# A change to a kernel

A Trainium2 kernel in Tile for eight cores. Each change is traced through the code before it is run; then its result is given, and at the end why.

## The inputs

From the reference program:

~~~python
kernel_name = 'mk_cond_resid_d2_seqx_r4_b4075b'
~~~

The reference program's inputs, by name, type and shape, before any split over the cores:

~~~text
x: bfloat16 [64, 64, 256]
cond_1024: bfloat16 [64, 256]
L0_cond_weight: bfloat16 [512, 512]
L0_cond_bias: bfloat16 [512]
L1_cond_gate_w: bfloat16 [768, 4]
L1_cond_gate_b: bfloat16 [4]
L1_cond_time_w: bfloat16 [256, 8]
L1_cond_time_b: bfloat16 [8]
L1_cond_ew1: bfloat16 [4, 256, 1024]
L1_cond_eb1: bfloat16 [4, 1024]
L1_cond_ew2: bfloat16 [4, 1024, 256]
L1_cond_eb2: bfloat16 [4, 256]
L1_cond_sw1: bfloat16 [256, 1024]
L1_cond_sb1: bfloat16 [1024]
L1_cond_sw2: bfloat16 [1024, 256]
L1_cond_sb2: bfloat16 [256]
~~~

## The kernel

This version passes the check below.

~~~python
import numpy as np
from contextlib import ExitStack
import concourse.bass as bass
from concourse import mybir
from concourse.libnrt import PhysicalAddress
from concourse.replica_groups import get_dma_mask_from_physical, logical_to_physical_core_id
BF = mybir.dt.bfloat16
F32 = mybir.dt.float32
ALU = mybir.AluOpType
ACT = mybir.ActivationFunctionType
ENG = mybir.EngineType
AX = mybir.AxisListType
TB = 8
T = 64
U = 256
E = 4
HEAD = 21
GROUPS = [(0, 8), (8, 21), (21, 32), (32, 42), (42, 50), (50, 57), (57, 64)]
WINDOW = 610.0
MM = 27.0
BLOCKS = [(0, 16), (16, 32), (32, 48), (48, 64)]
def live(g):
    t0, t1 = GROUPS[g]
    drop = (2,) if t1 <= HEAD else (1,) if t0 >= HEAD and t1 <= 2 * HEAD else ()
    return [e for e in (0, 1, 3, 2) if e not in drop]
def input_shard_spec():
    ax = ("core_a", "core_b", "hbm")
    return {"x": (ax, None, None), "cond_1024": (ax, None)}
def kernel(tc, ins, outs):
    nc = tc.nc
    out = outs[0]
    ng = len(GROUPS)
    with ExitStack() as es:
        cp = es.enter_context(tc.sbuf_pool(name="const", bufs=1))
        wk = es.enter_context(tc.sbuf_pool(name="work", bufs=2))
        x = ins["x"]
        xtok = cp.tile([128, 4, U], BF, name="xtok")
        w0 = cp.tile([128, 4, 512], BF, name="w0")
        w0d = ins["L0_cond_weight"][:, :].rearrange("(k p) n -> p k n", p=128)
        h0 = cp.tile([TB, U], BF, name="h0")
        brow = cp.tile([128, 512], BF, name="brow")
        rows = cp.tile([128, 128], BF, name="rows")
        def load_x(g, eng):
            eng.dma_start(out=xtok[:, g, :], in_=x[:, 16 * g:16 * g + 16, :].rearrange("b t u -> t b u"))
        nc.sync.dma_start(out=w0[:, 2:4, :], in_=w0d[:, 2:4, :])
        nc.scalar.dma_start(out=w0[:, 0:2, :], in_=w0d[:, 0:2, :])
        load_x(0, nc.sync)
        nc.scalar.dma_start(out=h0[:], in_=ins["cond_1024"][:, :])
        nc.vector.memset(brow[:], 0.0)
        nc.vector.memset(brow[0:1, 0:256], 1.0)
        nc.scalar.dma_start(out=brow[1:2, :], in_=ins["L0_cond_bias"][None, :])
        nc.scalar.preload_act_table_set("gelu_apprx_tanh_and_others")
        ident = cp.tile([128, 128], BF, name="ident")
        warm = cp.tile([128, 512], BF, name="warm")
        nc.gpsimd.memset(warm[:], 0.0)
        nc.gpsimd.memset(ident[:], 1.0)
        nc.gpsimd.affine_select(out=ident[:], in_=ident[:], compare_op=ALU.is_equal, fill=0.0, base=0,
                                pattern=[[-1, 128]], channel_multiplier=1)
        ones = cp.tile([128, 128], BF, name="ones")
        nc.gpsimd.memset(ones[:], 1.0)
        D0 = [[cp.tile([128, 8, 4], F32, name=f"d0_{q}{i}") for i in range(2)] for q in range(2)]
        for q in range(2):
            for i in range(2):
                nc.gpsimd.memset(D0[q][i][:, :, 0], 0.0)
                nc.gpsimd.memset(D0[q][i][:, :, 1], -1.0)
                nc.gpsimd.memset(D0[q][i][:, :, 3], 1.0)
        for g in range(1, 4):
            load_x(g, nc.sync)
        nc.vector.memset(rows[:], 0.0)
        nc.sync.dma_start(out=rows[0:32, :], in_=ins["L1_cond_eb1"][:, :].rearrange("e (c p) -> (e c) p", p=128))
        nc.sync.dma_start(out=rows[32:40, :], in_=ins["L1_cond_sb1"][:].rearrange("(c p) -> c p", p=128))
        nc.sync.dma_start(out=rows[40:48, :], in_=ins["L1_cond_eb2"][:, :].rearrange("e (c p) -> (e c) p", p=128))
        nc.sync.dma_start(out=rows[48:50, :], in_=ins["L1_cond_sb2"][:].rearrange("(c p) -> c p", p=128))
        w1 = [cp.tile([128, 2, 1024], BF, name=f"w1_{e}") for e in range(5)]
        w2 = [cp.tile([128, 8, U], BF, name=f"w2_{e}") for e in range(5)]
        for e in (4, 0, 1, 3, 2):
            a, b = (ins["L1_cond_sw1"][:, :], ins["L1_cond_sw2"][:, :]) if e == 4 else (ins["L1_cond_ew1"][e, :, :], ins["L1_cond_ew2"][e, :, :])
            nc.sync.dma_start(out=w1[e][:], in_=a.rearrange("(k p) n -> p k n", p=128))
            nc.sync.dma_start(out=w2[e][:], in_=b.rearrange("(k p) n -> p k n", p=128))
        rx = [cp.tile([64, 16, U], BF, name=f"rx{b}") for b in range(4)]
        for b in range(4):
            nc.sync.dma_start(out=rx[b][:], in_=warm[0:64, None, 0:U].to_broadcast([64, 16, U]))
        gw = cp.tile([128, 6, E], BF, name="gw")
        nc.gpsimd.dma_start(out=gw[:], in_=ins["L1_cond_gate_w"][:, :].rearrange("(a p) e -> p a e", p=128))
        tw = cp.tile([128, 2, 8], BF, name="tw")
        nc.gpsimd.dma_start(out=tw[:], in_=ins["L1_cond_time_w"][:, :].rearrange("(k p) e -> p k e", p=128))
        gb = cp.tile([TB, 12], BF, name="gb")
        nc.gpsimd.dma_start(out=gb[:, 0:4], in_=ins["L1_cond_gate_b"][None, :].broadcast_to([TB, 4]))
        nc.gpsimd.dma_start(out=gb[:, 4:12], in_=ins["L1_cond_time_b"][None, :].broadcast_to([TB, 8]))
        GT = cp.tile([128, 4, 2, E], BF, name="GT")
        gs = cp.tile([128, 6, E], F32, name="gs")
        nc.gpsimd.tensor_scalar(out=gs[:, 0:2, :], in0=gw[:, 0:2, :], scalar1=1.0 / 64, scalar2=None, op0=ALU.mult)
        nc.gpsimd.tensor_scalar(out=gs[:, 2:6, :], in0=gw[:, 2:6, :], scalar1=1.0 / 43, scalar2=None, op0=ALU.mult)
        nc.gpsimd.tensor_tensor(out=GT[:, 0], in0=gs[:, 0:2, :], in1=gs[:, 2:4, :], op=ALU.add)
        nc.gpsimd.tensor_tensor(out=GT[:, 1], in0=gs[:, 0:2, :], in1=gs[:, 4:6, :], op=ALU.add)
        nc.gpsimd.tensor_tensor(out=gs[:, 0:2, :], in0=gs[:, 0:2, :], in1=gs[:, 2:4, :], op=ALU.add)
        nc.gpsimd.tensor_tensor(out=GT[:, 2], in0=gs[:, 0:2, :], in1=gs[:, 4:6, :], op=ALU.add)
        nc.gpsimd.tensor_scalar(out=GT[:, 3], in0=GT[:, 2], scalar1=0.5, scalar2=None, op0=ALU.mult)
        xT = cp.tile([128, 2, T * TB], BF, name="xT")
        hT0 = cp.tile([128, 2, TB], BF, name="hT0")
        H0 = cp.tile([128, 2, TB], BF, name="H0")
        rowsT = cp.tile([128, 50], F32, name="rowsT")
        D1 = [cp.tile([128, 16, 4], F32, name=f"d1_{i}") for i in range(2)]
        hist = cp.tile([128, T, 16, 4], BF, name="hist")
        x1T = cp.tile([128, 2, T * TB], BF, name="x1T")
        base = cp.tile([128, 2, T * TB], BF, name="base")
        ysb = [cp.tile([128, 2, T * TB], BF, name=f"y{e}") for e in range(E)]
        prod = [cp.tile([128, 2, T * TB], BF, name=f"pr{e}") for e in range(E)]
        mine = [cp.tile([128, U], BF, name=f"mine{b}") for b in range(4)]
        S = cp.tile([128, 5, 16], BF, name="S")
        nc.gpsimd.memset(prod[2][:, :, 0:HEAD * TB], 0.0)
        nc.gpsimd.memset(prod[1][:, :, HEAD * TB:2 * HEAD * TB], 0.0)
        pR = es.enter_context(tc.psum_pool(name="pR", bufs=1))
        ps = es.enter_context(tc.psum_pool(name="ps", bufs=2))
        R = [[pR.tile([128, T, TB], F32, name=f"R{j}{q}") for q in range(2)] for j in range(2)]
        act_q, dve_q, pe_q = [], [], []
        clock = [0]
        held = {"l1": 0, "l2": 0, "hb": 0}
        def xpose(g, cut):
            p = ps.tile([128, 2, 128], BF, name="l2")
            held["l2"] += 1
            for k in range(2):
                nc.tensor.transpose(p[:, k, :], xtok[:, g, k * 128:(k + 1) * 128], ident[:])
            def copy(c0, c1):
                nc.vector.tensor_copy(xT[:, :, g * 128 + c0:g * 128 + c1], p[:, :, c0:c1])
                if c1 == 128:
                    held["l2"] -= 1
                    have[g] = clock[0]
            for c0, c1 in zip((0,) + cut, cut + (128,)):
                dve_q.append((200.0, lambda c0=c0, c1=c1: copy(c0, c1)))
        def pre(j, q, t0, t1, first):
            o = R[j][q][:, t0:t1, :]
            col = slice(j * 256 + q * 128, j * 256 + q * 128 + 128)
            res = []
            for i, (lhsT, rhs) in enumerate(((w0[:, 0, col], xT[:, 0, t0 * TB:t1 * TB]), (w0[:, 1, col], xT[:, 1, t0 * TB:t1 * TB]),
                                             (brow[:, col], ones[:, 0:(t1 - t0) * TB]))):
                res.append(((t1 - t0) * TB / 2.4 + 3, lambda: have.get(t0 // 16, 99) < clock[0],
                            lambda i=i, lhsT=lhsT, rhs=rhs: nc.tensor.matmul(o, lhsT=lhsT, rhs=rhs, start=first and i == 0, stop=False, skip_group_check=True)))
            return res
        have = {}
        always = lambda: True
        free = lambda slot: lambda: held[slot] < 2
        wp = ps.tile([128, 512], F32, name="l1")
        def keep_warm(n):
            for _ in range(n):
                nc.tensor.matmul(wp[:], lhsT=warm[:, 0:128], rhs=warm[:], start=True, stop=True)
        with tc.manual_schedule(engines={ENG.PE, ENG.DVE}):
            keep_warm(8)
            nc.vector.tensor_scalar(out=w0[:, 2:4, :], in0=w0[:, 2:4, :], scalar1=0.5, scalar2=None, op0=ALU.mult)
            xpose(0, (32,))
            p = ps.tile([128, 2, TB], BF, name="l2")
            for k in range(2):
                nc.tensor.transpose(p[:, k, :], h0[:, k * 128:(k + 1) * 128], ident[0:TB, 0:TB])
            dve_q.pop(0)[1]()
            nc.vector.tensor_scalar(out=H0[:], in0=p[:], scalar1=2.0, scalar2=None, op0=ALU.mult)
            nc.vector.tensor_copy(D1[0][:, :, 1:3], p[:].rearrange("p k b -> p (k b)")[:, :, None].to_broadcast([128, 16, 2]))
            dve_q.append((80.0, lambda: nc.vector.tensor_copy(hT0[:], p[:])))
            hflat = hT0[:].rearrange("p k b -> p (k b)")
            for q in range(2):
                for j in range(2):
                    for _, _, go in pre(j, q, 0, 4, True):
                        go()
        def ffn(g):
            t0, t1 = GROUPS[g]
            s = slice(t0 * TB, t1 * TB)
            n = (t1 - t0) * TB
            cpb = 4
            mm = n / 2.4 + 5.0
            blocks = [b for b, (u0, u1) in enumerate(BLOCKS) if u0 < t1 and t0 < u1]
            hs, p1, p2, done = {}, {}, {}, {}
            on_dve = lambda c: c < cpb and t1 < T
            def bias(e, c):
                def go():
                    if c % cpb and on_dve(c):
                        return
                    if c % cpb == 0:
                        held["l1"] += 1
                        p1[e] = ps.tile([128, cpb, n], F32, name="l1")
                    if c == 0:
                        hs[e] = wk.tile([128, 8, 104], BF, name="hs", bufs=4)
                        done[e] = []
                    if on_dve(c):
                        return
                    r0 = e * 8 + c
                    nc.tensor.matmul(p1[e][:, c % cpb:c % cpb + 2, :], lhsT=rows[:], rhs=ident[:, r0:r0 + 2, None].to_broadcast([128, 2, n]),
                                     start=(c % cpb == 0), stop=False, skip_group_check=True)
                return (0.0 if on_dve(c) else n / 1.2 + 4.0, free("l1") if c % cpb == 0 else always, go)
            def l1(e, c, k):
                def go():
                    nc.tensor.matmul(p1[e][:, c % cpb, :], lhsT=w1[e][:, k, c * 128:c * 128 + 128], rhs=x1T[:, k, s],
                                     start=(on_dve(c) and c % cpb == 0 and k == 0), stop=(k == 1), skip_group_check=True)
                    if c % cpb == cpb - 1 and k == 1:
                        pt = p1[e]
                        o = hs[e][:, c + 1 - cpb:c + 1, 0:n]
                        def gelu(src, slot):
                            held[slot] -= 1
                            nc.scalar.activation(out=o, in_=src, func=ACT.Gelu_apprx_tanh)
                            done[e].append(clock[0])
                        def add():
                            r0 = e * 8 + c + 1 - cpb
                            hb = wk.tile([128, cpb, 104], F32, name="hb", bufs=3)
                            held["l1"] -= 1
                            held["hb"] += 1
                            nc.vector.tensor_tensor(out=hb[:, :, 0:n], in0=pt[:], in1=rowsT[:, r0:r0 + cpb, None].to_broadcast([128, cpb, n]), op=ALU.add)
                            act_q.append((cpb * n / 1.2 + 52.0, lambda: gelu(hb[:, :, 0:n], "hb")))
                        if on_dve(c):
                            dve_q.append((cpb * n / 0.96 + 65.0, add))
                        else:
                            act_q.append((cpb * n / 1.2 + 52.0, lambda: gelu(pt[:], "l1")))
                return (mm, always, go)
            def l2(e, m, c):
                def ready():
                    return c > 0 or (len(done.get(e, ())) == 8 // cpb and done[e][-1] < clock[0] and (m == 1 or held["l2"] < 2))
                def go():
                    if m == 0 and c == 0:
                        held["l2"] += 1
                        p2[e] = ps.tile([128, 2, n], F32, name="l2")
                    pt = p2[e]
                    nc.tensor.matmul(pt[:, m, :], lhsT=w2[e][:, c, m * 128:m * 128 + 128], rhs=hs[e][:, c, 0:n], start=(c == 0), stop=(c == 7))
                    if m == 1 and c == 7:
                        def evac():
                            held["l2"] -= 1
                            for b in blocks:
                                todo[b] -= 1
                            if e == 4:
                                for k in range(2):
                                    nc.vector.scalar_tensor_tensor(out=base[:, k, s], in0=pt[:, k, :], scalar=rowsT[:, 48 + k:49 + k], in1=x1T[:, k, s],
                                                                   op0=ALU.add, op1=ALU.add)
                            else:
                                nc.vector.tensor_tensor(out=ysb[e][:, :, s], in0=pt[:], in1=rowsT[:, 40 + 2 * e:42 + 2 * e, None].to_broadcast([128, 2, n]), op=ALU.add)
                        dve_q.append(((2 * n if e == 4 else 2 * n) / 0.96 + (130.0 if e == 4 else 65.0), evac))
                return (mm, ready, go)
            order = [4] + live(g)
            res = []
            for i in range(len(order) + 1):
                if i < len(order):
                    for c0 in range(0, 8, cpb):
                        res += [bias(order[i], c) for c in range(c0, c0 + cpb, 2)]
                        res += [l1(order[i], c, k) for c in range(c0, c0 + cpb) for k in range(2)]
                if i > 0:
                    res += [l2(order[i - 1], m, c) for m in range(2) for c in range(8)]
            return res
        todo = [sum(1 + len(live(g)) for g, (t0, t1) in enumerate(GROUPS) if u0 < t1 and t0 < u1) for u0, u1 in BLOCKS]
        def run_pe(budget):
            while pe_q and budget >= 0.6 * pe_q[0][0] and pe_q[0][1]():
                cost, _, go = pe_q.pop(0)
                go()
                budget -= cost
            return budget
        def run_q(q, n_ready, budget):
            while q and n_ready > 0 and budget > 0:
                if q[0][0] > budget + 60:
                    break
                cost, go = q.pop(0)
                go()
                n_ready -= 1
                budget -= cost
        def x1_of(g):
            s = slice(*GROUPS[g])
            for k in range(2):
                v = lambda a: a[:, k, GROUPS[g][0] * TB:GROUPS[g][1] * TB].rearrange("p (t b) -> p t b", b=TB)
                nc.vector.scalar_tensor_tensor(out=v(x1T), in0=hist[:, s, k * TB:(k + 1) * TB, 3], scalar=0.5, in1=v(xT), op0=ALU.mult, op1=ALU.add)
        def region_sum(i, a, t0, t1):
            with nc.allow_low_precision(reason="fp32 sums, rounded once as matmul operands"):
                nc.vector.reduce_sum(S[:, i, :].rearrange("p (k b) -> p k b", b=TB), a[:, :, t0 * TB:t1 * TB].rearrange("p k (t b) -> p k b t", b=TB), axis=AX.X)
        def last_sum():
            with nc.allow_low_precision(reason="fp32 sums, rounded once as matmul operands"):
                nc.vector.reduce_sum(S[:, 4, :], hist[:, 57:62, :, 3].rearrange("p t j -> p j t"), axis=AX.X)
        smod = cp.tile([TB, 8], F32, name="smod")
        silu = cp.tile([128, 2, TB], BF, name="silu")
        th = cp.tile([128, 16], F32, name="th")
        def mod_act():
            nc.scalar.activation(out=th[:], in_=hflat, func=ACT.Tanh, scale=0.5)
        def mod_dve():
            nc.vector.tensor_scalar(out=th[:], in0=th[:], scalar1=0.5, scalar2=0.5, op0=ALU.mult, op1=ALU.add)
            nc.vector.tensor_tensor(out=silu[:].rearrange("p k b -> p (k b)"), in0=th[:], in1=hflat, op=ALU.mult)
        pm = []
        def mod_pe():
            held["l2"] += 1
            pm.append(ps.tile([TB, 8], F32, name="l2"))
            for k in range(2):
                nc.tensor.matmul(pm[0][:], lhsT=silu[:, k, :], rhs=tw[:, k, :], start=(k == 0), stop=(k == 1))
            def fin():
                held["l2"] -= 1
                nc.vector.tensor_tensor(out=smod[:], in0=pm[0][:], in1=gb[:, 4:12], op=ALU.add)
            g2 = cp.tile([TB, 4], F32, name="g2")
            dve_q.append((80.0, fin))
            dve_q.append((200.0, lambda: nc.vector.tensor_scalar(out=smod[:, 0:4], in0=smod[:, 0:4], scalar1=1.0, scalar2=None, op0=ALU.add)))
            dve_q.append((200.0, lambda: nc.vector.tensor_tensor(out=g2[:], in0=smod[:, 0:4], in1=gb[:, 0:4], op=ALU.mult)))
            dve_q.append((200.0, lambda: nc.vector.tensor_tensor(out=smod[:, 4:8], in0=smod[:, 4:8], in1=g2[:], op=ALU.add)))
        def rows_pe():
            held["l2"] += 1
            pr = ps.tile([128, 128], BF, name="l2")
            nc.tensor.transpose(pr[:], rows[:], ident[:])
            def fin():
                held["l2"] -= 1
                nc.vector.tensor_copy(rowsT[:], pr[:, 0:50])
            dve_q.append((110.0, fin))
        pz = []
        def gate_mm(r, k, lhsT, first=False, last=False):
            if not pz:
                held["l2"] += 1
                pz.append(ps.tile([TB, E], F32, name="l2"))
            nc.tensor.matmul(pz[0][:], lhsT=lhsT, rhs=GT[:, r, k, :], start=first, stop=last, skip_group_check=True)
        def gate_early():
            res = []
            for i, r in enumerate((0, 1, 2, 2, 3)):
                for k in range(2):
                    first = i == 0 and k == 0
                    res.append((MM, free("l2") if first else always, lambda r=r, k=k, i=i, first=first: gate_mm(r, k, S[:, i, k * TB:(k + 1) * TB], first=first)))
            return res
        def gate_late(t):
            for k in range(2):
                gate_mm(3, k, hist[:, t, k * TB:(k + 1) * TB, 3], last=(t == T - 1 and k == 1))
        gend = {t1: g for g, (t0, t1) in enumerate(GROUPS)}
        gend = {t1: g for g, (t0, t1) in enumerate(GROUPS)}
        with tc.manual_schedule(engines={ENG.PE, ENG.Activation, ENG.DVE}):
            for t in range(T):
                clock[0] = t
                par = t % 2
                for k in range(2):
                    rhs = H0[:, k, :] if t == 0 else hist[:, t - 1, k * TB:(k + 1) * TB, 3]
                    for q in range(2):
                        for j in range(2):
                            col = j * 256 + q * 128
                            nc.tensor.matmul(R[j][q][:, t, :], lhsT=w0[:, 2 + k, col:col + 128], rhs=rhs,
                                             start=False, stop=True, skip_group_check=True)
                for q in range(2):
                    nc.scalar.activation(out=D0[q][par][:, :, 2], in_=R[0][q][:, t, :], func=ACT.Tanh, scale=0.5)
                    nc.scalar.activation(out=D1[par][:, q * TB:(q + 1) * TB, 0:4:3].rearrange("p i j -> p j i"),
                                         in_=R[1][q][:, t, None, :].to_broadcast([128, 2, TB]), func=ACT.Tanh)
                for q in range(2):
                    nc.vector.tensor_tensor_scan(out=hist[:, t, q * TB:(q + 1) * TB, :].rearrange("p i j -> p (i j)"),
                                                 data0=D0[q][par][:].rearrange("p i j -> p (i j)"),
                                                 data1=D1[par][:, q * TB:(q + 1) * TB, :].rearrange("p i j -> p (i j)"),
                                                 initial=0.0, op0=ALU.mult, op1=ALU.add)
                if t + 1 < T:
                    nc.vector.tensor_scalar(out=D1[1 - par][:, :, 1:3], in0=hist[:, t, :, 3:4].to_broadcast([128, 16, 2]), scalar1=0.5, scalar2=None,
                                            op0=ALU.mult)
                if t == 0:
                    for g in range(4):
                        if g < 3:
                            pe_q.append((110.0, free("l2"), lambda g=g: xpose(g + 1, ())))
                        for q in range(2):
                            for j in range(2):
                                pe_q += pre(j, q, max(4, 16 * g), 16 * g + 16, False)
                if t == 1:
                    act_q.append((100, mod_act))
                if t == 2:
                    dve_q.append((150.0, mod_dve))
                if t == 4:
                    pe_q.insert(0, (2 * MM, free("l2"), mod_pe))
                if t == 6:
                    pe_q.append((56.0, free("l2"), rows_pe))
                for i, at, a, t0, t1 in ((0, 22, x1T, 0, 21), (1, 43, x1T, 21, 42), (3, 51, xT, 57, 64), (2, 58, x1T, 42, 57)):
                    if t == at:
                        dve_q.append((61.0 + 16 * (t1 - t0), lambda i=i, a=a, t0=t0, t1=t1: region_sum(i, a, t0, t1)))
                if t == 61:
                    dve_q.insert(0, (160.0, last_sum))
                na, nd = len(act_q), len(dve_q)
                if t == 62:
                    pe_q[0:0] = gate_early()
                if t == 63:
                    pe_q.insert(0, (2 * MM, always, lambda: gate_late(62)))
                left = run_pe(WINDOW if t >= 8 else 330.0)
                if t < 8 and left > 200:
                    keep_warm(1)
                run_q(act_q, na, 500.0)
                left = 540.0
                if t + 1 in gend:
                    g = gend[t + 1]
                    x1_of(g)
                    left -= 130.0 + 2 * TB * (GROUPS[g][1] - GROUPS[g][0])
                    pe_q += ffn(g)
                run_q(dve_q, nd, left)
        print("left over PE ns", sum(i[0] for i in pe_q), len(dve_q), len(act_q))
        wv = cp.tile([128, E, TB], BF, name="wv")
        def gate_ops():
            V = nc.vector
            til = lambda n, sh: cp.tile(sh, F32, name=n)
            z, d, q, den, pr, rank = (til(n, [TB, E]) for n in ("z", "d", "q", "den", "pr", "rank"))
            m, s2, gt, both = til("m", [TB, 1]), til("s2", [TB, 1]), til("gt", [TB, E, E]), til("both", [TB, 2 * E])
            wd = cp.tile([TB, E, TB], BF, name="wd")
            cmp = []
            for e in range(E):
                if e > 0:
                    cmp.append(lambda e=e: V.tensor_scalar(out=gt[:, e, 0:e], in0=z[:, 0:e], scalar1=z[:, e:e + 1], scalar2=None, op0=ALU.is_ge))
                cmp.append(lambda e=e: V.tensor_scalar(out=gt[:, e, e:E], in0=z[:, e:E], scalar1=z[:, e:e + 1], scalar2=None, op0=ALU.is_gt))
            def spread():
                pw = ps.tile([128, E, TB], F32, name="l2")
                nc.tensor.matmul(pw[:], lhsT=ones[0:TB, 0:128], rhs=wd[:], start=True, stop=True)
                V.tensor_copy(wv[:], pw[:])
            return [
                lambda: V.tensor_tensor(out=z[:], in0=pz[0][:], in1=smod[:, 0:4], op=ALU.mult),
                lambda: V.tensor_tensor(out=z[:], in0=z[:], in1=smod[:, 4:8], op=ALU.add),
                lambda: V.reduce_max(m[:], z[:], axis=AX.X),
                cmp[0],
                lambda: V.tensor_scalar(out=d[:], in0=z[:], scalar1=m[:, 0:1], scalar2=None, op0=ALU.subtract),
                lambda: nc.scalar.activation(out=q[:], in_=d[:], func=ACT.Tanh, scale=0.5),
            ] + cmp[1:] + [
                lambda: V.reduce_sum(rank[:], gt[:], axis=AX.X),
                lambda: V.tensor_scalar(out=den[:], in0=q[:], scalar1=-1.0, scalar2=1.0, op0=ALU.mult, op1=ALU.add),
                lambda: V.reciprocal(den[:], den[:]),
                lambda: V.scalar_tensor_tensor(out=pr[:], in0=q[:], scalar=1.0, in1=den[:], op0=ALU.add, op1=ALU.mult),
                lambda: V.scalar_tensor_tensor(out=both[:, 0:E], in0=rank[:], scalar=1.5, in1=pr[:], op0=ALU.is_lt, op1=ALU.mult),
                lambda: V.tensor_scalar(out=both[:, E:2 * E], in0=pr[:], scalar1=1e-8, scalar2=None, op0=ALU.mult),
                lambda: V.reduce_sum(s2[:], both[:], axis=AX.X),
                lambda: V.reciprocal(s2[:], s2[:]),
                lambda: V.scalar_tensor_tensor(out=wd[:], in0=both[:, 0:E, None].to_broadcast([TB, E, TB]), scalar=s2[:, 0:1],
                                               in1=ident[0:TB, None, 0:TB].to_broadcast([TB, E, TB]), op0=ALU.mult, op1=ALU.mult),
                spread,
            ]
        regions = {0: [(0, 512)], 1: [(0, 168), (336, 512)], 2: [(168, 512)], 3: [(0, 512)]}
        def products(b):
            for e in range(E):
                for lo, hi in regions[e]:
                    lo, hi = max(lo, b * 128), min(hi, b * 128 + 128)
                    if lo < hi:
                        nt = (hi - lo) // TB
                        v = lambda a: a[:, :, lo:hi].rearrange("p k (t b) -> p k t b", b=TB)
                        nc.vector.tensor_tensor(out=v(prod[e]), in0=v(ysb[e]), in1=wv[:, e, None, None, :].to_broadcast([128, 2, nt, TB]), op=ALU.mult)
        def combine(b):
            po = ps.tile([128, U], F32, name="l2")
            terms = [base] + prod
            for k in range(2):
                for i, a in enumerate(terms):
                    lhsT = a[:, k, b * 128:(b + 1) * 128]
                    nc.tensor.matmul(po[:, k * 128:(k + 1) * 128], lhsT=lhsT, rhs=ident[:], start=(i == 0), stop=(i == len(terms) - 1))
            nc.scalar.copy(mine[b][:], po[:])
        with tc.manual_schedule(engines={ENG.PE, ENG.Activation, ENG.DVE}):
            gate_late(T - 1)
            if dve_q:
                dve_q.pop(0)[1]()
            ops = gate_ops()
            nxt, ready, step, made = 0, 0, 0, {}
            while nxt < 4:
                clock[0] += 1
                step += 1
                na, nd = len(act_q), len(dve_q)
                if made.get(nxt, 999) < step:
                    combine(nxt)
                    nxt += 1
                run_pe(600.0)
                for _ in range((2, 3, 5, 5, 3, 3)[step - 1] if step <= 6 else 99):
                    if ops:
                        ops.pop(0)()
                if not ops and ready < 4 and todo[ready] == 0:
                    products(ready)
                    made[ready] = step
                    ready += 1
                for _ in range(na):
                    act_q.pop(0)[1]()
                for _ in range(min(nd, 1 if ops else 3)):
                    dve_q.pop(0)[1]()
        with tc.collective(replica_groups=[list(range(8))], shared_outs=[r[:] for r in rx], sems=4) as cc:
            for arm in tc.SwitchCoreId([ENG.Pool], n=128):
                rank = arm.logical % 8
                route = {}
                root = PhysicalAddress.from_phys(logical_to_physical_core_id(arm.logical - rank))
                if rank:
                    mask = get_dma_mask_from_physical(arm.pa.phys, root.phys)
                    engines = [i for i in range(16) if mask >> i & 1]
                    for b in range(4):
                        moves = []
                        for j, i in enumerate(engines):
                            moves.append(bass.RemoteDMATransfer(
                                pieces=[([bass.Src(mine[b][8 * t:8 * t + 8, :])],
                                         [bass.Dst(rx[b][8 * rank:8 * rank + 8, t, :], rid=arm.pa.rid, pnc=root.pnc, write_sem=cc.sems[b].sem)])
                                        for t in range(j, 16, len(engines))], dma_engine_mask=1 << i))
                        cc.remote_dma_fused(moves)
                else:
                    cc.wait_entry_barrier(synchronizes=[r[:] for r in rx])
                    n = sum(get_dma_mask_from_physical(logical_to_physical_core_id(arm.logical + r), root.phys).bit_count() for r in range(1, 8))
                    for b in range(4):
                        cc.wait_inc(cc.sems[b], n, acquire=[rx[b][:]])
        for b in range(4):
            ts = slice(16 * b, 16 * b + 16)
            nc.sync.dma_start(out=out[0:8, ts, :].rearrange("b t u -> t b u"), in_=mine[b][:])
            nc.sync.dma_start(out=out[8:64, ts, :], in_=rx[b][8:64, :, :])
~~~

## The check

Each version is built for the chip and then run in the instruction-level simulator with its race detector on. The run must end, and the outputs must be finite and agree with the reference within bounds. A version can fail by a data race, a semaphore race, a deadlock, NaN or inf, wrong values, a read of memory that it has not written, or a refusal by the build. The simulator fills memory that was never written with NaN and refuses most reads of bytes that still belong to an earlier tile. Tile gives a tile its slot at its first write; tiles of one tag take their slots in the order in which the code first writes them, while other ready work may be reordered; a deadlock over slots is found when the kernel is built.

## Change 1, to the kernel above

~~~diff
--- before.py
+++ after.py
@@ -15,9 +15,11 @@
 U = 256
 E = 4
 HEAD = 21
-GROUPS = [(0, 8), (8, 21), (21, 32), (32, 42), (42, 50), (50, 57), (57, 64)]
+GROUPS = [(0, 6), (6, 13), (13, 21), (21, 32), (32, 42), (42, 50), (50, 57), (57, 64)]
 WINDOW = 610.0
 MM = 27.0
+W1 = {4: 2, 0: 6, 1: 9, 3: 13, 2: 17}
+W2 = {4: 4, 0: 8, 1: 11, 3: 15, 2: 19}
 BLOCKS = [(0, 16), (16, 32), (32, 48), (48, 64)]
 def live(g):
     t0, t1 = GROUPS[g]
@@ -67,10 +69,6 @@
         for g in range(1, 4):
             load_x(g, nc.sync)
         nc.vector.memset(rows[:], 0.0)
-        nc.sync.dma_start(out=rows[0:32, :], in_=ins["L1_cond_eb1"][:, :].rearrange("e (c p) -> (e c) p", p=128))
-        nc.sync.dma_start(out=rows[32:40, :], in_=ins["L1_cond_sb1"][:].rearrange("(c p) -> c p", p=128))
-        nc.sync.dma_start(out=rows[40:48, :], in_=ins["L1_cond_eb2"][:, :].rearrange("e (c p) -> (e c) p", p=128))
-        nc.sync.dma_start(out=rows[48:50, :], in_=ins["L1_cond_sb2"][:].rearrange("(c p) -> c p", p=128))
         w1 = [cp.tile([128, 2, 1024], BF, name=f"w1_{e}") for e in range(5)]
         w2 = [cp.tile([128, 8, U], BF, name=f"w2_{e}") for e in range(5)]
         for e in (4, 0, 1, 3, 2):
@@ -80,6 +78,10 @@
         rx = [cp.tile([64, 16, U], BF, name=f"rx{b}") for b in range(4)]
         for b in range(4):
             nc.sync.dma_start(out=rx[b][:], in_=warm[0:64, None, 0:U].to_broadcast([64, 16, U]))
+        nc.gpsimd.dma_start(out=rows[0:32, :], in_=ins["L1_cond_eb1"][:, :].rearrange("e (c p) -> (e c) p", p=128))
+        nc.gpsimd.dma_start(out=rows[32:40, :], in_=ins["L1_cond_sb1"][:].rearrange("(c p) -> c p", p=128))
+        nc.gpsimd.dma_start(out=rows[40:48, :], in_=ins["L1_cond_eb2"][:, :].rearrange("e (c p) -> (e c) p", p=128))
+        nc.gpsimd.dma_start(out=rows[48:50, :], in_=ins["L1_cond_sb2"][:].rearrange("(c p) -> c p", p=128))
         gw = cp.tile([128, 6, E], BF, name="gw")
         nc.gpsimd.dma_start(out=gw[:], in_=ins["L1_cond_gate_w"][:, :].rearrange("(a p) e -> p a e", p=128))
         tw = cp.tile([128, 2, 8], BF, name="tw")
@@ -113,7 +115,7 @@
         pR = es.enter_context(tc.psum_pool(name="pR", bufs=1))
         ps = es.enter_context(tc.psum_pool(name="ps", bufs=2))
         R = [[pR.tile([128, T, TB], F32, name=f"R{j}{q}") for q in range(2)] for j in range(2)]
-        act_q, dve_q, pe_q = [], [], []
+        act_q, dve_q, pe_q, pre_q = [], [], [], []
         clock = [0]
         held = {"l1": 0, "l2": 0, "hb": 0}
         def xpose(g, cut):
@@ -140,17 +142,18 @@
         have = {}
         always = lambda: True
         free = lambda slot: lambda: held[slot] < 2
-        wp = ps.tile([128, 512], F32, name="l1")
         def keep_warm(n):
             for _ in range(n):
+                wp = ps.tile([128, 512], F32, name="l1")
                 nc.tensor.matmul(wp[:], lhsT=warm[:, 0:128], rhs=warm[:], start=True, stop=True)
         with tc.manual_schedule(engines={ENG.PE, ENG.DVE}):
             keep_warm(8)
             nc.vector.tensor_scalar(out=w0[:, 2:4, :], in0=w0[:, 2:4, :], scalar1=0.5, scalar2=None, op0=ALU.mult)
-            xpose(0, (32,))
+            xpose(0, (64,))
             p = ps.tile([128, 2, TB], BF, name="l2")
             for k in range(2):
                 nc.tensor.transpose(p[:, k, :], h0[:, k * 128:(k + 1) * 128], ident[0:TB, 0:TB])
+            keep_warm(1)
             dve_q.pop(0)[1]()
             nc.vector.tensor_scalar(out=H0[:], in0=p[:], scalar1=2.0, scalar2=None, op0=ALU.mult)
             nc.vector.tensor_copy(D1[0][:, :, 1:3], p[:].rearrange("p k b -> p (k b)")[:, :, None].to_broadcast([128, 16, 2]))
@@ -158,8 +161,9 @@
             hflat = hT0[:].rearrange("p k b -> p (k b)")
             for q in range(2):
                 for j in range(2):
-                    for _, _, go in pre(j, q, 0, 4, True):
+                    for _, _, go in pre(j, q, 0, 8, True):
                         go()
+            keep_warm(1)
         def ffn(g):
             t0, t1 = GROUPS[g]
             s = slice(t0 * TB, t1 * TB)
@@ -168,27 +172,28 @@
             mm = n / 2.4 + 5.0
             blocks = [b for b, (u0, u1) in enumerate(BLOCKS) if u0 < t1 and t0 < u1]
             hs, p1, p2, done = {}, {}, {}, {}
-            on_dve = lambda c: c < cpb and t1 < T
+            by_dve = {}
+            on_dve = lambda e, c: by_dve.get((e, c // cpb))
             def bias(e, c):
                 def go():
-                    if c % cpb and on_dve(c):
-                        return
+                    if c % cpb == 0:
+                        by_dve[e, c // cpb] = n <= 72 and not dve_q and clock[0] < T - 2
                     if c % cpb == 0:
                         held["l1"] += 1
                         p1[e] = ps.tile([128, cpb, n], F32, name="l1")
                     if c == 0:
                         hs[e] = wk.tile([128, 8, 104], BF, name="hs", bufs=4)
                         done[e] = []
-                    if on_dve(c):
+                    if on_dve(e, c):
                         return
                     r0 = e * 8 + c
                     nc.tensor.matmul(p1[e][:, c % cpb:c % cpb + 2, :], lhsT=rows[:], rhs=ident[:, r0:r0 + 2, None].to_broadcast([128, 2, n]),
                                      start=(c % cpb == 0), stop=False, skip_group_check=True)
-                return (0.0 if on_dve(c) else n / 1.2 + 4.0, free("l1") if c % cpb == 0 else always, go)
+                return (n / 1.2 + 4.0, lambda: c % cpb or (held["l1"] < 2 and clock[0] >= W1[e]), go)
             def l1(e, c, k):
                 def go():
                     nc.tensor.matmul(p1[e][:, c % cpb, :], lhsT=w1[e][:, k, c * 128:c * 128 + 128], rhs=x1T[:, k, s],
-                                     start=(on_dve(c) and c % cpb == 0 and k == 0), stop=(k == 1), skip_group_check=True)
+                                     start=(on_dve(e, c) and c % cpb == 0 and k == 0), stop=(k == 1), skip_group_check=True)
                     if c % cpb == cpb - 1 and k == 1:
                         pt = p1[e]
                         o = hs[e][:, c + 1 - cpb:c + 1, 0:n]
@@ -203,14 +208,14 @@
                             held["hb"] += 1
                             nc.vector.tensor_tensor(out=hb[:, :, 0:n], in0=pt[:], in1=rowsT[:, r0:r0 + cpb, None].to_broadcast([128, cpb, n]), op=ALU.add)
                             act_q.append((cpb * n / 1.2 + 52.0, lambda: gelu(hb[:, :, 0:n], "hb")))
-                        if on_dve(c):
+                        if on_dve(e, c):
                             dve_q.append((cpb * n / 0.96 + 65.0, add))
                         else:
                             act_q.append((cpb * n / 1.2 + 52.0, lambda: gelu(pt[:], "l1")))
                 return (mm, always, go)
             def l2(e, m, c):
                 def ready():
-                    return c > 0 or (len(done.get(e, ())) == 8 // cpb and done[e][-1] < clock[0] and (m == 1 or held["l2"] < 2))
+                    return c > 0 or (clock[0] >= W2[e] and len(done.get(e, ())) == 8 // cpb and done[e][-1] < clock[0] and (m == 1 or held["l2"] < 2))
                 def go():
                     if m == 0 and c == 0:
                         held["l2"] += 1
@@ -314,7 +319,7 @@
                 gate_mm(3, k, hist[:, t, k * TB:(k + 1) * TB, 3], last=(t == T - 1 and k == 1))
         gend = {t1: g for g, (t0, t1) in enumerate(GROUPS)}
         gend = {t1: g for g, (t0, t1) in enumerate(GROUPS)}
-        with tc.manual_schedule(engines={ENG.PE, ENG.Activation, ENG.DVE}):
+        with tc.manual_schedule(engines={ENG.PE, ENG.Activation, ENG.DVE, ENG.Pool}):
             for t in range(T):
                 clock[0] = t
                 par = t % 2
@@ -335,22 +340,22 @@
                                                  data1=D1[par][:, q * TB:(q + 1) * TB, :].rearrange("p i j -> p (i j)"),
                                                  initial=0.0, op0=ALU.mult, op1=ALU.add)
                 if t + 1 < T:
-                    nc.vector.tensor_scalar(out=D1[1 - par][:, :, 1:3], in0=hist[:, t, :, 3:4].to_broadcast([128, 16, 2]), scalar1=0.5, scalar2=None,
+                    nc.gpsimd.tensor_scalar(out=D1[1 - par][:, :, 1:3], in0=hist[:, t, :, 3:4].to_broadcast([128, 16, 2]), scalar1=0.5, scalar2=None,
                                             op0=ALU.mult)
                 if t == 0:
                     for g in range(4):
-                        if g < 3:
-                            pe_q.append((110.0, free("l2"), lambda g=g: xpose(g + 1, ())))
                         for q in range(2):
                             for j in range(2):
-                                pe_q += pre(j, q, max(4, 16 * g), 16 * g + 16, False)
+                                pre_q += pre(j, q, max(8, 16 * g), 16 * g + 16, False)
+                if t < 3:
+                    pe_q.append((110.0, free("l2"), lambda g=t: xpose(g + 1, ())))
                 if t == 1:
                     act_q.append((100, mod_act))
                 if t == 2:
                     dve_q.append((150.0, mod_dve))
                 if t == 4:
                     pe_q.insert(0, (2 * MM, free("l2"), mod_pe))
-                if t == 6:
+                if t == 3:
                     pe_q.append((56.0, free("l2"), rows_pe))
                 for i, at, a, t0, t1 in ((0, 22, x1T, 0, 21), (1, 43, x1T, 21, 42), (3, 51, xT, 57, 64), (2, 58, x1T, 42, 57)):
                     if t == at:
@@ -362,9 +367,14 @@
                     pe_q[0:0] = gate_early()
                 if t == 63:
                     pe_q.insert(0, (2 * MM, always, lambda: gate_late(62)))
-                left = run_pe(WINDOW if t >= 8 else 330.0)
-                if t < 8 and left > 200:
+                npre = 0
+                while npre < min(3, len(pre_q)) and pre_q[npre][1]():
+                    npre += 1
+                left = run_pe(WINDOW - 57.0 * npre)
+                if left > 250 and not held["l1"]:
                     keep_warm(1)
+                for _ in range(npre):
+                    pre_q.pop(0)[2]()
                 run_q(act_q, na, 500.0)
                 left = 540.0
                 if t + 1 in gend:
~~~

### Trace

1. The diff, hunk by hunk.
 - `GROUPS` goes from seven to eight groups (`(0, 6), (6, 13), (13, 21)` replace two). `W1`, `W2` are new clock gates.
 - The four `rows` loads move from the sync queue to the gpsimd queue.
 - `pre_q` is added.
 - `keep_warm` takes a new `l1` tile for each matmul.
 - Prologue: cut 64 instead of 32, `pre` over 0..8 instead of 0..4, two more `keep_warm(1)`.
 - `ffn`: `by_dve` is decided in `bias`; `W1` gates layer 1 and `W2` gates layer 2.
 - Main loop: Pool joins the manual engines. The `D1[1 - par][:, :, 1:3]` update moves to gpsimd. `xpose` is queued at t=0..2, `rows_pe` at t=3, and up to three `pre_q` entries run per step.

2. Group tables. `n` is 48, 56, 64, 88, 80, 64, 56, 56. `hs` and `hb` are 104 wide, and p1 needs at most 4*88*4 = 1408 bytes of a 2048-byte bank. Boundaries 21 and 42 are kept, so `live` drops expert 2 below 21 and expert 1 in 21..42, as `regions` and the zeroed `prod` columns expect. `todo` is computed from `GROUPS`. Both gates have keys 0 to 4.

3. `rows`. `nc.vector.memset(rows[:], 0.0)` still precedes the four DMAs in the code, and Tile orders the overlapping writes. The readers are `rows_pe` and the bias matmuls, all later. The loads went through HWDGE before, which the Trainium skill says cannot cast, so dtypes match. `rowsT` is emitted by `fin` at t=4 from the FIFO `dve_q`; the first `add` or `evac` cannot be queued until group 0 enters `pe_q` at t=5. Written first.

4. `keep_warm` and `l1`. Does a warm tile take the slot of a live `p1`? Banks: four `R` tiles fill four, `l1` and `l2` with two slots each fill the other four. In the prologue there is no `p1`, so warm tiles rotate on PE alone. In the loop the guard is `not held["l1"]`, and `held["l1"] -= 1` runs in `add` or `gelu`, in the call that emits the read. So every earlier `p1` already has its read in the program, and PE waits only on DVE or ACT work placed earlier. No cycle.

5. `l2` at the start. The tile for `h0` is not counted in `held`. At t=0 the live tiles are `xpose(0)` and the `h0` tile; `held["l2"]` is 1, so `xpose(1)` is emitted and needs slot 0. Its release is `copy(64,128)` on DVE, emitted later in that step. Does that copy depend on PE work behind `xpose(1)`? It follows the t=0 scans, which need the t=0 recurrent matmuls, and those precede `xpose(1)` on PE. PE stalls and resumes. At t=1 `xpose(2)` takes the slot freed by the `hT0` copy of t=0; t=2 has copy 1 already emitted. Closed.

6. Accumulation in `R`. The prologue `pre` with `first=True` sets start once per bank, clearing the bits of the whole 2 KiB. It reads `xT` columns 0..64, written by the first copy. Later `pre` calls have start False: the first of three overwrites clear bits, the next two add, as the Trainium skill's PSUM page states. They must precede the recurrent matmul of their step. `have[0]` becomes 0 at t=0, so entries run from t=1: 12 per block, three per step. Columns 8..16 finish at t=4 (needed at 8), 16..32 at t=8, 32..48 at t=12, 48..64 at t=16 (needed at 48). `have[1..3]` are 1, 2, 3, before their blocks start at 5, 9, 13. Same-bank ACT reads of `R` are ordered by Tile.

7. The Pool update. SBUF in, SBUF out, bf16 to fp32, one tensor input: no PSUM operand, and `gpsimd.tensor_scalar` is a form the code already uses on `gs`. It reads `hist[:, t]` after both scans and writes columns 1:3 of the other `D1`, while ACT writes columns 0 and 3. Is the write over the scan's old read ordered? Scan t-1 read `D1[1 - par]`; scan t+1 reads the new value; Tile tracks both. Partitions stay within each core. Earlier Pool work depends only on loads and memsets, so Pool is not trapped behind a later instruction.

8. `by_dve`. It is set when c % 4 == 0 in `bias`, ahead of the four `l1` columns in FIFO order. If true, the bias matmuls are skipped and `start` is true at the first column, k=0; other columns find clear bits and overwrite. If false, the first bias matmul starts the bank and covers columns c, c+1, then c+2, c+3. `add` supplies `rowsT` exactly in the true case. Could `hb` with three slots lock DVE? A new add requires an empty `dve_q`, so about one per step enters, and `act_q` takes about two gelus of at most 265 in each 500 budget. Outstanding stays below three.

9. End of loop. `last_sum` is first in `dve_q` at t=61. The region sum queued at 58 costs 301, and with a budget of 540 it is out by about t=59, before `gate_early` reads `S` at t=62. Can `gate_early` be blocked by `held["l2"]` at 2, letting `gate_late(62)` go first? Two layer-2 blocks are separated by a layer-1 block of about 650 PE ns, over one 610 window, and a 182 ns evacuation fits after the 160 of `last_sum`. `held` is at most 1 there, and ten matmuls of 27 fit in one window.

10. Tail. `pz` keeps one count in `held`, so only one `p2` is outstanding when `spread` runs at step 7, while the slot of `pz` is already read. `todo` reaches zero only after the evacuations are emitted, so `products` reads written `ysb`. Queues drain there without budgets for ACT.

11. Weighing. The riskiest new access is the per-call `l1` tile of `keep_warm`, closed by `not held["l1"]` together with the decrement at the emitting read; next is the Pool write into `D1`, ordered by tracked accesses. What remains is residual risk in queue timing near t=62. The expectation is that the check passes.

Verdict before the run: it passes the check (chance of passing: 84 in 100).

### Result

The version passed the check.

## Why change 1 passed

A near version read memory that it had not written, or went out of bounds:

~~~text
concourse.bass_interp.WorkerFailure: Worker process crashed during simulation: 1 (exit code 1), 2 (exit code 1), 3 (exit code 1), 4 (exit code 1), 5 (exit code 1), 6 (exit code 1), 7 (exit code 1), 8 (exit code 1)
Worker 1 raised RuntimeError: Attempt to read data for sbuf tensor rowsT_191 (id: 40) accessed memory that's uninitialized
(The other workers' errors are in this exception's `raised`, and on stderr.)
~~~

From that version to this one:

~~~diff
--- before.py
+++ after.py
@@ -356,5 +356,5 @@
                 if t == 4:
                     pe_q.insert(0, (2 * MM, free("l2"), mod_pe))
-                if t == 6:
+                if t == 3:
                     pe_q.append((56.0, free("l2"), rows_pe))
                 for i, at, a, t0, t1 in ((0, 22, x1T, 0, 21), (1, 43, x1T, 21, 42), (3, 51, xT, 57, 64), (2, 58, x1T, 42, 57)):
~~~

`rowsT` has one writer, `fin`, which `rows_pe` queues. Its readers are `add` and both branches of `evac` in `ffn`. Step order decides, since `pe_q` is served only from its head. The group change moves the first boundary from 8 to 6, so `pe_q += ffn(g)` for group 0 now runs at t=5, where the old kernel ran it at t=7.

In the passing version `if t == 3:` appends `rows_pe` before that. It runs at t=3, and `fin` is emitted at t=4, behind the last transpose copy. No `add` or `evac` can be queued earlier.

The near version appends it at t=6, behind every matmul of group 0. An `evac`, or an `add`, is then emitted before `fin`. The message names `rowsT` as uninitialized, and the only differing line is this step number. Which read came first is not named; layer 1 of expert 0 stands in `pe_q` before layer 2 of the shared expert, so likely an `add` of expert 0. In the old kernel t=6 was safe because group 0 entered at t=7.

The rule comes from the code (FIFO order of emission) and the message (a read before any write).

On a chip. No chip run of this version is shown, and a pass in the simulator leaves that open.

The trace in hindsight. The forecast was right. Step 3 decided it: `fin` at t=4, group 0 entering at t=5. Step 9 is false in "Two layer-2 blocks are separated by a layer-1 block": in the last two turns of the loop in `ffn`, `l2` of the next-to-last expert is followed directly by `l2` of the last. Its "`held` is at most 1 there" thus rests on an incomplete argument and on estimated costs. Step 8 is false in "about two gelus of at most 265" as a rate for `act_q`: the gelus of the groups with `n` of 88 and 80 cost about 345 and 319, so only one of them fits a step; they use no `hb`, but they share the queue with those that do. The recounts of 1408 bytes, 12 entries per block and `spread` at step 7 hold.

To carry over. When a first group boundary moves earlier in a hand-scheduled kernel, recheck that each one-time producer queued at a fixed step still enters the FIFO, and is emitted, before the first group's readers.
